# A change to a kernel

A Trainium2 kernel in Tile for eight cores. Each change is traced through the code before it is run; then its result is given, and at the end why.

## The inputs

From the reference program:

~~~python
kernel_name = 'mk_xattn_ffn_d1_seqx_r2_a7e938'
~~~

The reference program's inputs, by name, type and shape, before any split over the cores:

~~~text
x: bfloat16 [8, 1024, 512]
ctx_1024: bfloat16 [8, 64, 512]
L0_xattn_Wq: bfloat16 [512, 512]
L0_xattn_bq: bfloat16 [512]
L0_xattn_Wk: bfloat16 [512, 512]
L0_xattn_bk: bfloat16 [512]
L0_xattn_Wv: bfloat16 [512, 512]
L0_xattn_bv: bfloat16 [512]
L0_xattn_Wo: bfloat16 [512, 512]
L0_xattn_bo: bfloat16 [512]
L0_ffn_w_freq_real: bfloat16 [512, 512]
L0_ffn_w_freq_imag: bfloat16 [512, 512]
L0_ffn_bias: bfloat16 [512]
~~~

## The kernel

This version passes the check below.

~~~python
import ml_dtypes
import numpy as np
from concourse import bass, mybir
from concourse.libnrt import ArmIdentity, get_fabric
BF = mybir.dt.bfloat16
F32 = mybir.dt.float32
ET = mybir.EngineType
AF = mybir.ActivationFunctionType
OP = mybir.AluOpType
ALL = ("core_a", "core_b", "hbm")
D = 512
ISQ = 1.0 / float(np.sqrt(32.0))
def input_shard_spec():
    return {"x": (ALL, None, None), "ctx_1024": (ALL, None, None)}
def rank0_of(arm):
    base = arm.logical - arm.logical % 8
    for k in range(128):
        a = ArmIdentity(k, n=128)
        if a.logical == base:
            return a.pa
def dft_tables():
    n = np.arange(D)
    ang = 2.0 * np.pi * (np.outer(n, n) % D) / D
    c, s = np.cos(ang), np.sin(ang)
    c1, s1 = c.copy(), s.copy()
    c1[0], s1[0] = 0.0, 0.0
    f1 = np.zeros((8, 128, 4, 192))
    for r in range(8):
        rows = np.array([t * 128 + 16 * r + i for t in range(4) for i in range(16)])
        blk = np.concatenate([c1[:, rows], s1[:, rows], -c1[:, rows]], axis=1)
        f1[r] = blk.reshape(4, 128, 192).transpose(1, 0, 2)
    f2 = np.stack([c, s], axis=1).reshape(4, 128, 2, D).transpose(1, 0, 2, 3) / D
    return f1.astype(ml_dtypes.bfloat16), f2.astype(ml_dtypes.bfloat16)
def kernel(tc, ins, outs):
    nc = tc.nc
    out = outs[0]
    x = ins["x"]
    ctx = ins["ctx_1024"]
    fab = get_fabric()
    f1_np, f2_np = dft_tables()
    ident_d = nc.inline_tensor(np.eye(128).astype(ml_dtypes.bfloat16), name="ident_c")
    f1_d = nc.inline_tensor(f1_np.reshape(8, 128, 768), name="f1_c")
    f2_d = nc.inline_tensor(f2_np.reshape(128, 4096), name="f2_c")
    pid = nc.sync.partition_id()
    with (
        tc.sbuf_pool(name="const", bufs=1) as cp,
        tc.sbuf_pool(name="work", bufs=3) as wp,
        tc.sbuf_pool(name="big", bufs=2) as bp,
        tc.psum_pool(name="pst", bufs=2) as pst,
        tc.psum_pool(name="psm", bufs=2) as psm,
        tc.psum_pool(name="pss", bufs=2) as pss,
        tc.psum_pool(name="psa", bufs=1) as psa,
    ):
        ident = cp.tile([128, 128], BF, name="ident")
        wn = {}
        for k in ("Wq", "Wk", "Wv", "Wo"):
            wn[k] = cp.tile([128, 4, D], BF, name="n" + k)
        ctxn = cp.tile([64, D], BF, name="ctxn")
        xt = [cp.tile([128, D], BF, name=f"x{j}") for j in range(8)]
        wr = cp.tile([128, 4, D], BF, name="wr")
        wi = cp.tile([128, 4, D], BF, name="wi")
        f1 = cp.tile([128, 4, 192], BF, name="f1")
        f2 = cp.tile([128, 4, 2, D], BF, name="f2")
        brow = {k: cp.tile([1, D], BF, name="b" + k) for k in ("bq", "bk", "bv")}
        bbc = {k: cp.tile([128, D], BF, name="b" + k) for k in ("bo", "fb")}
        def wload(eng, t, name):
            eng.dma_start(out=t[:], in_=ins[name][:, :].rearrange("(c p) i -> p c i", p=128))
        def xload(j):
            nc.sync.dma_start(out=xt[j][:], in_=x[0, j * 128:(j + 1) * 128, :])
        def row(nm):
            return ins[nm][:].rearrange("(a n) -> a n", a=1)
        nc.sync.dma_start(out=ident[:], in_=ident_d[:, :])
        xload(0)
        xload(1)
        wload(nc.sync, wn["Wq"], "L0_xattn_Wq")
        for k in ("bq", "bk", "bv"):
            nc.gpsimd.dma_start(out=brow[k][:], in_=row("L0_xattn_" + k))
        nc.sync.dma_start(out=ctxn[:], in_=ctx[0, :, :])
        wload(nc.sync, wn["Wk"], "L0_xattn_Wk")
        xload(2)
        xload(3)
        nc.gpsimd.dma_start(out=bbc["bo"][:], in_=row("L0_xattn_bo").to_broadcast([128, D]))
        nc.gpsimd.dma_start(out=bbc["fb"][:], in_=row("L0_ffn_bias").to_broadcast([128, D]))
        wload(nc.sync, wn["Wv"], "L0_xattn_Wv")
        nc.sync.dma_start(out=f1[:].rearrange("p a b -> p (a b)"),
                          in_=f1_d[bass.ds(pid, 1), :, :].rearrange("a p f -> p (a f)"))
        wload(nc.sync, wr, "L0_ffn_w_freq_real")
        wload(nc.sync, wi, "L0_ffn_w_freq_imag")
        wload(nc.sync, wn["Wo"], "L0_xattn_Wo")
        nc.sync.dma_start(out=f2[:].rearrange("p a b c -> p (a b c)"), in_=f2_d[:, :])
        for j in range(4, 8):
            xload(j)
        nc.scalar.preload_act_table_set("natural_log_exp_and_others")
        eps = cp.tile([128, 1], F32, name="eps")
        nc.vector.memset(eps[:], 1e-5)
        ones = cp.tile([1, 128], BF, name="ones")
        nc.vector.memset(ones[:], 1.0)
        kbd = cp.tile([128, 4, 2, 128], BF, name="kbd")
        nc.vector.memset(kbd[:], 0.0)
        vbd = cp.tile([128, 8, 66], BF, name="vbd")
        nc.vector.memset(vbd[:], 0.0)
        nc.vector.memset(vbd[0:64, :, 32:33], 1.0)
        nc.vector.memset(vbd[64:128, :, 65:66], 1.0)
        Mall = cp.tile([128, 4, D], BF, name="Mall")
        mine = cp.tile([64, D], BF, name="mine")
        stage = [cp.tile([128, D], BF, name=f"st{j}") for j in range(8)]
        land = cp.tile([128, 7, 8, D], BF, name="land")
        xb = [cp.tile([128, D], BF, name=f"xb{j}") for j in range(8)]
        wT = {k: cp.tile([128, 4, D], BF, name="t" + k) for k in wn}
        ctxT = cp.tile([128, 4, 2, 64], BF, name="ctxT")
        bqc = cp.tile([128, 4], F32, name="bqc")
        AT = cp.tile([128, 4, 128], BF, name="AT")
        def vcopy(o, i):
            nc.vector.tensor_copy(o, i)
        def scopy(o, i):
            nc.scalar.copy(o, i)
        def weight_t(k, i, copy):
            ps = pst.tile([128, D], BF, name="psT")
            for o in range(4):
                nc.tensor.transpose(ps[:, o * 128:(o + 1) * 128], wn[k][:, o, i * 128:(i + 1) * 128], ident[:])
            copy(wT[k][:, i, :], ps[:])
        def transpose_tile(dst, src, copy):
            ps = pst.tile([128, 4, 128], BF, name="psT")
            for i in range(4):
                nc.tensor.transpose(ps[:, i, :], src[:, i * 128:(i + 1) * 128], ident[:])
            copy(dst, ps[:])
        def stats(src, nm):
            st = wp.tile([128, 6], F32, name="st")
            mv = wp.tile([128, 2], F32, name="mv" + nm)
            nc.vector.bn_stats(st[:], src)
            nc.vector.bn_aggr(mv[:], st[:])
            return mv
        def rstd(mv, nm):
            rs = wp.tile([128, 1], F32, name="rs" + nm)
            nc.scalar.activation(rs[:], mv[:, 1:2], AF.Ln, bias=eps[:])
            nc.scalar.activation(rs[:], rs[:], AF.Exp, scale=-0.5)
            return rs
        xT, xn, ex, qT, mv1, mv2, rs2, x1, x1b, at, aT, x1T, pa, po = ({} for _ in range(14))
        def ln1_stats(j):
            mv1[j] = stats(xt[j][:], "a")
            nc.gpsimd.tensor_tensor(xb[j][:], xt[j][:], bbc["bo"][:], OP.add)
        def ln1_apply(j):
            rs = rstd(mv1[j], "a")
            xn[j] = wp.tile([128, D], BF, name="xn")
            nc.vector.tensor_scalar(xn[j][:], xt[j][:], mv1[j][:, 0:1], rs[:], OP.subtract, OP.mult)
        def ln1_t(j, copy):
            c = j // 2
            if c not in xT:
                xT[c] = wp.tile([128, 4, 256], BF, name="xT")
            transpose_tile(xT[c][:, :, (j % 2) * 128:(j % 2) * 128 + 128], xn[j], copy)
        def qproj(c, t):
            if c not in qT:
                qT[c] = bp.tile([128, 4, 256], BF, name="qT")
                ex[c] = bp.tile([128, 8, 256], BF, name="ex")
            ps = psm.tile([128, 256], F32, name="psM")
            for i in range(4):
                nc.tensor.matmul(ps[:], lhsT=wT["Wq"][:, i, t * 128:(t + 1) * 128],
                                 rhs=xT[c][:, i, :], start=(i == 0), stop=(i == 3))
            nc.scalar.activation(qT[c][:, t, :], ps[:], AF.Identity, bias=bqc[:, t:t + 1])
        sp = {}
        def score(c, t):
            sp[c, t] = pss.tile([128, 2, 256], F32, name="psS")
            for u in range(2):
                nc.tensor.matmul(sp[c, t][:, u, :], lhsT=kbd[:, t, u, :], rhs=qT[c][:, t, :], start=True, stop=True)
        def expo(c, t):
            nc.scalar.activation(ex[c][:, 2 * t:2 * t + 2, :], sp[c, t][:], AF.Exp)
        def av(j):
            o = (j % 2) * 128
            pa[j] = psa.tile([128, 2, 512], F32, name="psA")
            for u in range(8):
                nc.tensor.matmul(pa[j][:, u // 4, (u % 4) * 66:(u % 4) * 66 + 66], lhsT=ex[j // 2][:, u, o:o + 128],
                                 rhs=vbd[:, u, :], start=True, stop=True)
        def norm(j):
            pv = pa[j][:, :, 0:264].rearrange("p a (h e) -> p a h e", e=33)
            rc = wp.tile([128, 2, 8, 1], F32, name="rc")
            nc.vector.reciprocal(rc[:], pv[:, :, :, 32:33])
            at[j] = wp.tile([128, D], BF, name="at")
            nc.vector.tensor_tensor(at[j][:].rearrange("p (a h e) -> p a h e", a=2, h=8), pv[:, :, :, 0:32],
                                    rc[:].to_broadcast([128, 2, 8, 32]), OP.mult)
        def attn_t(j, copy):
            aT[j] = wp.tile([128, 4, 128], BF, name="aT")
            transpose_tile(aT[j][:], at[j], copy)
        def wo(j):
            po[j] = psm.tile([128, D], F32, name="psM")
            for t in range(4):
                nc.tensor.matmul(po[j][:], lhsT=aT[j][:, t, :], rhs=wT["Wo"][:, t, :], start=(t == 0), stop=(t == 3))
        def resid(j):
            x1[j] = wp.tile([128, D], BF, name="x1")
            nc.vector.tensor_tensor(x1[j][:], po[j][:], xb[j][:], OP.add)
        def ln2(j):
            mv2[j] = stats(x1[j][:], "b")
            x1b[j] = wp.tile([128, D], BF, name="x1b")
            nc.vector.tensor_tensor(x1b[j][:], x1[j][:], bbc["fb"][:], OP.add)
        def ln2_r(j):
            rs2[j] = rstd(mv2[j], "b")
        def x1_t(j, copy):
            x1T[j] = wp.tile([128, 4, 128], BF, name="x1T")
            transpose_tile(x1T[j][:], x1[j], copy)
        def ffn(j):
            po[j, "f"] = psm.tile([128, D], F32, name="psM")
            for t in range(4):
                nc.tensor.matmul(po[j, "f"][:], lhsT=x1T[j][:, t, :], rhs=Mall[:, t, :], start=(t == 0), stop=(t == 3))
        def final(j):
            nc.vector.scalar_tensor_tensor(stage[j][:], po[j, "f"][:], rs2[j][:], x1b[j][:], OP.mult, OP.add)
        def ctx_t():
            ps = pst.tile([128, 4, 64], BF, name="psT")
            for i in range(4):
                nc.tensor.transpose(ps[:, i, :], ctxn[:, i * 128:(i + 1) * 128], ident[0:64, 0:64])
            vcopy(ctxT[:, :, 0, :], ps[:])
            scopy(ctxT[:, :, 1, :], ps[:])
        def qbias():
            psb = psm.tile([128, 4], F32, name="psM")
            for t in range(4):
                nc.tensor.matmul(psb[:, t:t + 1], lhsT=brow["bq"][:, t * 128:(t + 1) * 128], rhs=ones[:, 0:1],
                                 start=True, stop=True)
            vcopy(bqc[:], psb[:])
        def keys():
            psk = psm.tile([128, 4, 64], F32, name="psM")
            for t in range(4):
                for i in range(4):
                    nc.tensor.matmul(psk[:, t, :], lhsT=wT["Wk"][:, i, t * 128:(t + 1) * 128], rhs=ctxT[:, i, 0, :],
                                     start=(i == 0), stop=False)
                nc.tensor.matmul(psk[:, t, :], lhsT=brow["bk"][:, t * 128:(t + 1) * 128], rhs=ones[:, 0:64],
                                 start=False, stop=True)
            for h in range(4):
                dst = kbd[32 * h:32 * h + 32, :, h // 2, (h % 2) * 64:(h % 2) * 64 + 64]
                if h % 2:
                    nc.scalar.mul(dst, psk[32 * h:32 * h + 32, :, :], ISQ)
                else:
                    nc.vector.tensor_scalar(dst, psk[32 * h:32 * h + 32, :, :], ISQ, None, OP.mult)
        def values():
            psv = psm.tile([128, D], F32, name="psM")
            for i in range(4):
                nc.tensor.matmul(psv[:], lhsT=ctxT[:, i, :, :].rearrange("p a k -> p (a k)"), rhs=wT["Wv"][:, i, :],
                                 start=(i == 0), stop=False)
            nc.tensor.matmul(psv[:], lhsT=ones[:], rhs=brow["bv"][:], start=False, stop=True)
            pv = psv[:].rearrange("p (u a d) -> p u a d", u=8, a=2)
            vcopy(vbd[0:64, :, 0:32], pv[0:64, :, 0, :])
            scopy(vbd[64:128, :, 33:65], pv[64:128, :, 1, :])
        def spec1():
            psA = psm.tile([128, 4, 128], F32, name="psM")
            for k in range(4):
                for d in range(4):
                    nc.tensor.matmul(psA[:, k, :], lhsT=wr[:, d, k * 128:(k + 1) * 128], rhs=f1[:, d, 0:128],
                                     start=(d == 0), stop=False)
                    nc.tensor.matmul(psA[:, k, :], lhsT=wi[:, d, k * 128:(k + 1) * 128], rhs=f1[:, d, 64:192],
                                     start=False, stop=(d == 3))
            vcopy(AT[:], psA[:])
        def spec2():
            psM_ = psm.tile([64, D], F32, name="psM")
            for k in range(4):
                for a in range(2):
                    nc.tensor.matmul(psM_[:], lhsT=AT[:, k, a * 64:(a + 1) * 64], rhs=f2[:, k, a, :],
                                     start=(k == 0 and a == 0), stop=(k == 3 and a == 1))
            vcopy(mine[:], psM_[:])
            with tc.collective(replica_groups=[list(range(8))], shared_outs=[Mall[:]], sems=1) as cc:
                inc = cc.remote_dma_broadcast_einops(Mall[:], mine[:], remote_sem=cc.sems[0],
                                                     repeat="R (t i) c -> S (R i) t c",
                                                     sizes={"t": 4, "i": 16})
                cc.wait_inc(cc.sems[0], inc, acquire=[Mall[:]])
        def slot(s):
            c, t0 = s // 2 + 1, 2 * (s % 2)
            back, front = s < 8, s < 6
            if back:
                av(s)
            if s:
                resid(s - 1)
            if back:
                norm(s)
            if front:
                qproj(c, t0)
                qproj(c, t0 + 1)
            if s:
                x1_t(s - 1, scopy)
                ln2(s - 1)
            if front:
                score(c, t0)
                expo(c, t0)
            if s:
                ln2_r(s - 1)
            if s + 4 < 8:
                ln1_t(s + 4, scopy)
            if back:
                attn_t(s, scopy)
            if front:
                score(c, t0 + 1)
                expo(c, t0 + 1)
            if s + 5 < 8:
                ln1_stats(s + 5)
                ln1_apply(s + 5)
            if s:
                ffn(s - 1)
            if back:
                wo(s)
            if s:
                final(s - 1)
        with tc.manual_schedule(engines={ET.PE, ET.DVE, ET.Activation}):
            ln1_stats(0)
            ln1_apply(0)
            ln1_stats(1)
            ln1_apply(1)
            ln1_t(0, vcopy)
            ln1_t(1, vcopy)
            for i in range(4):
                weight_t("Wq", i, scopy if i % 2 else vcopy)
            ctx_t()
            qbias()
            qproj(0, 0)
            qproj(0, 1)
            for i in range(4):
                weight_t("Wk", i, scopy if i % 2 else vcopy)
            ln1_stats(2)
            ln1_stats(3)
            ln1_apply(2)
            ln1_apply(3)
            keys()
            qproj(0, 2)
            qproj(0, 3)
            score(0, 0)
            expo(0, 0)
            score(0, 1)
            expo(0, 1)
            ln1_t(2, vcopy)
            ln1_t(3, vcopy)
            score(0, 2)
            expo(0, 2)
            score(0, 3)
            expo(0, 3)
            for i in range(4):
                weight_t("Wv", i, scopy if i % 2 else vcopy)
            values()
            spec1()
            for i in range(4):
                weight_t("Wo", i, scopy if i % 2 else vcopy)
            ln1_stats(4)
            ln1_apply(4)
            spec2()
            for s in range(9):
                slot(s)
        with tc.collective(replica_groups=[list(range(8))], shared_outs=[land[:]], sems=8) as cc:
            sems = cc.sems
            for arm in tc.SwitchCoreId(engines=[ET.Pool], n=128):
                r = arm.logical % 8
                d = rank0_of(arm)
                if r != 0:
                    m = fab.get_dma_mask(arm.pa.rid, int(arm.pa.se_id), d.rid, int(d.se_id))
                    for j in range(8):
                        cc.remote_dma(land[:, r - 1, j, :], stage[j][:], remote_sem=sems[j],
                                      pid=d.pnc, routing_id=d.rid, dma_engine_mask=m)
                else:
                    cc.wait_entry_barrier(synchronizes=[land[:]])
                    for j in range(8):
                        cc.wait_inc(sems[j], 80, acquire=[land[:, :, j, :]])
        for arm in tc.SwitchCoreId(engines=[ET.SP], n=128):
            if arm.logical % 8 == 0:
                for j in range(8):
                    nc.sync.dma_start(out=out[0, j * 128:(j + 1) * 128, :], in_=stage[j][:])
                    nc.sync.dma_start(out=out[1:8, j * 128:(j + 1) * 128, :].rearrange("b p d -> p b d"),
                                      in_=land[:, :, j, :])
~~~

## The check

Each version is built for the chip and then run in the instruction-level simulator with its race detector on. The run must end, and the outputs must be finite and agree with the reference within bounds. A version can fail by a data race, a semaphore race, a deadlock, NaN or inf, wrong values, a read of memory that it has not written, or a refusal by the build. The simulator fills memory that was never written with NaN and refuses most reads of bytes that still belong to an earlier tile. Tile gives a tile its slot at its first write; tiles of one tag take their slots in the order in which the code first writes them, while other ready work may be reordered; a deadlock over slots is found when the kernel is built. The race detector takes semaphore waits and drains, with what follows from them, as order. Queue order serves between TensorE's matmuls and transposes, except in the row-tile case below; on another engine it does not order a compute instruction's write after an earlier compute instruction's read, whatever the distance. It also counts as data races, when nothing orders them, two engines on one PSUM bank and 32-partition quadrant, reads included; two matmuls from different row tiles of one tiling mode into one bank and quadrant; and two Pool instructions in which different Q7 cores both read or both write the same 16 partitions, the cores being counted from each operand's start partition. A wait on an engine's compute instruction covers its earlier compute instructions. Most reads of SBUF or PSUM bytes last written under another tensor's name are refused, padding included.

## Change 1, to the kernel above

~~~diff
--- before.py
+++ after.py
@@ -161,7 +161,7 @@
         def score(c, t):
             sp[c, t] = pss.tile([128, 2, 256], F32, name="psS")
             for u in range(2):
-                nc.tensor.matmul(sp[c, t][:, u, :], lhsT=kbd[:, t, u, :], rhs=qT[c][:, t, :], start=True, stop=True)
+                nc.tensor.matmul(sp[c, t][:, u, :], lhsT=kbd[64 * u:64 * u + 64, t, u, :], rhs=qT[c][64 * u:64 * u + 64, t, :], start=True, stop=True)
         def expo(c, t):
             nc.scalar.activation(ex[c][:, 2 * t:2 * t + 2, :], sp[c, t][:], AF.Exp)
         def av(j):
~~~

### Trace

1. The diff has one hunk, in `score(c, t)`. The `lhsT` operand becomes `kbd[64*u:64*u+64, t, u, :]` and `rhs` becomes `qT[c][64*u:64*u+64, t, :]`. The contraction shrinks from 128 to 64 partitions. The output `sp[c, t][:, u, :]` (pool `pss`, tag `psS`, shape [128, 2, 256] F32) and the flags `start=True, stop=True` stay as they were. No tile, semaphore or instruction is added or removed.

2. Values: does the narrower contraction drop any non-zero term? `kbd` is zeroed by `nc.vector.memset(kbd[:], 0.0)` and filled in `keys()` by `dst = kbd[32 * h:32 * h + 32, :, h // 2, (h % 2) * 64:(h % 2) * 64 + 64]`.
   - h=0: partitions 0–31, u=0, columns 0–63.
   - h=1: partitions 32–63, u=0, columns 64–127.
   - h=2: partitions 64–95, u=1, columns 0–63.
   - h=3: partitions 96–127, u=1, columns 64–127.

   For u=0 the non-zero rows are 0–63, and the slice is 0:64. For u=1 they are 64–127, and the slice is 64:128. The rows left out held only zeros, so the products are the same.

3. Written bytes: `qT[c][:, t, :]` is written on all 128 partitions by the activation in `qproj`, under the name `qT`, before `score(c, t)` is traced. In the prologue `qproj(0, 0..3)` precede `score(0, 0..3)`. In slot s=0, `qproj(1, 0)` and `qproj(1, 1)` precede `score(1, 0)` and `score(1, 1)`. Slot s=5 does the same for c=3, t=2 and 3. Both new reads are subsets of the old ones, and the memset covers all of `kbd`.

4. Legality: for u=0 both operands start at partition 0, and for u=1 both start at partition 64. Each has K=64, M=128, N=256. The Trainium skill, "TensorE: Matmul & The Clock Gate", states that the row of the tile position follows the start partition of `lhsT` and `rhs`, at 0, 32, 64 or 96. Both starts are on that list and agree within each matmul. The output starts at PSUM partition 0 and its 256 fp32 columns fit within the 512 of one bank. The operands are legal, and u=0 runs on row tile 0 while u=1 runs on row tile 64.

5. PSUM placement: `sp[c, t]` holds 2 × 256 × 4 = 2048 bytes per partition, exactly one bank. u=0 writes bytes 0–1023 and u=1 writes bytes 1024–2047, both on partitions 0–127. The two matmuls of one `score` call therefore write the same bank in all four quadrants.

6. Accumulation flags: the second `start=True` clears the written-bits over the whole bank, but not the data. Each half is a single matmul with nothing accumulating after it, so u=0's result survives for `expo`. The flags cause no fault.

7. Order between the two matmuls: is anything more than queue order between them? The loop is `for u in range(2):` with the two matmuls adjacent on TensorE. Neither reads what the other writes, and their byte ranges are disjoint. Waits that precede u=0 (on `kbd`, on `qT`, on the `psS` slot) refer to other engines' work. Any wait before u=1 refers to the writers of `kbd[64:128]` (h=2 on VectorE, h=3 on ScalarE), not to the completion of u=0. Tile gives two TensorE instructions on one bank queue order only. Before the change both used the full 128 rows, and queue order served. Now they come from different row tiles of the same 64-row mode.

8. The Trainium skill, "PSUM — Partial Sum Buffer", states that different row tiles may not access one bank at the same time. It also states that software must synchronise them, and that two such writes into one bank and quadrant raise the collision error at four or more fp32 columns. Here there are 256 columns each. The check names this case as a data race and excludes row tiles from what queue order covers. The first such pair is `score(0, 0)` in the prologue, right after `qproj(0, 3)`. It recurs in all 16 `score` calls, on every core.

9. Remaining places. With `bufs=2`, `score(0, 0)` and `score(0, 1)` take different banks. `score(0, 2)` reuses the first slot only after `expo(0, 0)` has read it, a semaphore wait that follows both earlier matmuls. `expo` waits on the later matmul, which covers the earlier one. The neighbouring full-array matmuls and transposes write `psm`, `pst` and `psa` tiles in other banks. Slot counts, space and the collectives are untouched.

10. Weighing: values, written bytes, operand legality and flags all close. One fault stands. The u=0 and u=1 matmuls of `score`, on row tiles 0 and 64, write one PSUM bank with no semaphore between them. This holds on every schedule and is first met at `score(0, 0)`. A refusal at build for the same cause is a lesser possibility that no printed line shows. The forecast is a data race by PSUM bank conflict.

Verdict before the run: it fails with a data race (chance of passing: 6 in 100).

### Result

The version failed with a data race.

~~~text
concourse.bass_interp.WorkerRaceCondition: Worker process crashed during simulation: 1 (exit code 1), 2 (exit code 1), 3 (exit code 1), 4 (exit code 1), 5 (exit code 1), 6 (exit code 1), 7 (exit code 1), 8 (exit code 1)
Worker 1 raised bass_rust.PsumBankConflict: PSUM bank conflict (core 0): PE WRITE(psS_367) and the earlier PE WRITE(psS_367) both use PSUM bank 4, partitions 0-31, and nothing orders them: the earlier instruction is PE instruction #170 and engine PE is only synchronized with PE instructions through #152. PSUM collision: two Tensor Engine matmuls from different row tiles (stationary operands at SBUF partitions 0 and 64, tiling mode 64x128) write the same PSUM bank quadrant (partitions 0-127 and 0-127) without ordering. The PE array runs different row tiles of one tiling mode concurrently; on tr [cut]
Prior Instruction I-368 :  PE Matmult out=[dt.float32@psS_367_set:[[512, 128], [1, 256]]] in=[dt.bfloat16@qT_272_set:[[1024, 64], [1, 256]], dt.bfloat16@kbd_168_set:[[1024, 64], [1, 128]]] start_tensor_calc=True stop_tensor_calc=True tile_size=(64, 128) tile_position=(0, 0) ldweights=False  layer=timed_kernel
Current Instruction I-369 :  PE Matmult out=[dt.float32@psS_367_set+256:[[512, 128], [1, 256]]] in=[dt.bfloat16@qT_272_set+65536:[[1024, 64], [1, 256]], dt.bfloat16@kbd_168_set+65664:[[1024, 64], [1, 128]]] start_tensor_calc=True stop_tensor_calc=True tile_size=(64, 128) tile_position=(64, 0) ldweights=False  update:S[PE_88]+=2 layer=timed_kernel
Prior Instruction Traceback:
File "kernel.py", line 319, in kernel
score(0, 0)
File "kernel.py", line 164, in score
nc.tensor.matmul(sp[c, t][:, u, :], lhsT=kbd[64 * u:64 * u + 64, t, u, :], rhs=qT[c][64 * u:64 * u + 64, t, :], start=True, stop=True)
~~~

## Trying a fix

Steps 7 and 8 found this fault. I-368 (u=0, tile_position (0, 0), PE #170) and I-369 (u=1, position (64, 0)) both write psS_367 in bank 4, with PE synchronized only through #152. A bank per row tile removes the conflict; the message's tail is cut.

~~~diff
--- before.py
+++ after.py
@@ -160,9 +160,10 @@
         sp = {}
         def score(c, t):
-            sp[c, t] = pss.tile([128, 2, 256], F32, name="psS")
             for u in range(2):
-                nc.tensor.matmul(sp[c, t][:, u, :], lhsT=kbd[64 * u:64 * u + 64, t, u, :], rhs=qT[c][64 * u:64 * u + 64, t, :], start=True, stop=True)
+                sp[c, t, u] = pss.tile([128, 256], F32, name="psS")
+                nc.tensor.matmul(sp[c, t, u][:], lhsT=kbd[64 * u:64 * u + 64, t, u, :], rhs=qT[c][64 * u:64 * u + 64, t, :], start=True, stop=True)
         def expo(c, t):
-            nc.scalar.activation(ex[c][:, 2 * t:2 * t + 2, :], sp[c, t][:], AF.Exp)
+            for u in range(2):
+                nc.scalar.activation(ex[c][:, 2 * t + u, :], sp[c, t, u][:], AF.Exp)
         def av(j):
             o = (j % 2) * 128
~~~

Each half now has its own bank; a 1 KiB tile is padded to one, so `pss` keeps two and PSUM stays at eight. One `score` fills both slots, and the next waits for the preceding `expo`, which also orders the row tiles on reuse. Every printed `score` is followed by its `expo` before the next, so no slot deadlock is expected. The values are unchanged. A hidden second fault is the remaining, small risk. Chance of passing: 92 in 100.

The patched version passed the check.

The run confirms that one bank per row tile clears the fault; the patched version was not run on a chip. The patch cures it and keeps both 64-row slices. It gives up part of the double buffering: one `score` takes both `psS` slots, so the next one's matmuls wait for reads by the `expo` before it. `expo` becomes two activations, 32 in all instead of 16. The printed code shows no other place to mend.

## Why change 1 failed

The rule: matmuls from different row tiles of one tiling mode may not write one PSUM bank and quadrant without synchronisation (the Trainium skill, "PSUM — Partial Sum Buffer"). Before the change both matmuls of `score` used all 128 rows, so queue order served for the shared tile.

A chip would be harmed: that page reports error 1004 for such writes at four or more fp32 columns, and these have 256 (chip not run).

The trace in hindsight. The forecast was right. Steps 5, 7 and 8 decided it, and they hold. The count of 16 `score` calls holds (4 in the prologue, 2 in each of 6 slots), but recurrence in the later calls is not shown by the run. The doubt in step 10 about a build refusal is settled: the build accepted the operands, as step 4 argued. The patched version keeps the same slices, which supports step 2 on values in the simulator. Step 9's "other banks" rested on the allocator rule rather than on printed addresses; the passing run fits it. No second fault showed.

To carry over. When a change slices `lhsT` and `rhs` to fewer partitions with different start partitions, the matmuls land on different row tiles: compute each output's byte range and check that no two outputs from different row tiles of one tiling mode share a PSUM bank and quadrant without a wait or an explicit drain between them. Disjoint columns within one bank do not protect them.
